# A change to a kernel

A Trainium2 kernel in raw Bass. Each change is traced through the code before it is run; then its result is given, and at the end why.

## The inputs

From the reference program:

~~~python
kernel_name = 'mk_decoder_preln_d1_seqx_r4_f9e012'
~~~

The reference program's inputs, by name, type and shape:

~~~text
x: float32 [1, 2048, 256]
ctx_1024: float32 [1, 1601, 256]
mask_BxSxS2_bf1: bool [1, 2048, 1601]
L0_attn_Wq: float32 [256, 256]
L0_attn_bq: float32 [256]
L0_attn_Wv: float32 [256, 256]
L0_attn_bv: float32 [256]
L0_attn_anomaly_matrix: float32 [256, 256]
L0_xattn_Wq: float32 [256, 256]
L0_xattn_Wkv: float32 [256, 512]
L0_xattn_Wo: float32 [256, 256]
L0_ffn_W1: float32 [4, 256, 1024]
L0_ffn_b1: float32 [4, 1024]
L0_ffn_W2: float32 [4, 1024, 256]
L0_ffn_b2: float32 [4, 256]
L0_ffn_Wg: float32 [256, 4]
L0_ffn_bg: float32 [4]
~~~

## The kernel

This version passes the check below. Parts that the changes do not touch are left out, as marked.

~~~python
from contextlib import ExitStack
import numpy as np
import concourse.bass as bass
from concourse import mybir
ALU = mybir.AluOpType
ACT = mybir.ActivationFunctionType
AX = mybir.AxisListType
F32 = mybir.dt.float32
F32R = mybir.dt.float32r
F16 = mybir.dt.float16
BF16 = mybir.dt.bfloat16
U8 = mybir.dt.uint8
I32 = mybir.dt.int32
U32 = mybir.dt.uint32
P = 128
N = 2048
D = 256
C = D // P
T = N // P
M = 1601
H = 4
HD = D // H
KB = 402
# ... lines 24 to 26 left out
NB = N // 512
E = 4
DF = 1024
FC = DF // P
EPS = 1e-5
PAD_BIAS = -3.38e38
MAX_CAP = 3.0e38
MASKED = 3.4e38
REGION = N + P
SPARE = E * REGION
REC = D + 4
# ... lines 38 to 43 stand in the diff
WE = 2 * C * DF
NG = -(-MC // 4)
XG = [range(4 * g, min(4 * g + 4, MC)) for g in range(NG)]
BANKS = {("x", 2, 2): 0, ("x", 2, 3): 1, ("xn",): 2, ("x", 3, 0): 0, ("xq",): 2, ("qs",): 2,
         ("x", 3, 1): 1, ("x", 3, 2): 2, ("s", 0): 0, ("x", 3, 3): 1, ("s", 1): 2, ("s", 2): 0,
         ("sum",): 2, ("s", 3): 0, ("o",): 1, ("x", 0, 0): 0, ("wo",): 1, ("x", 0, 1): 1,
         ("x", 0, 2): 0, ("x", 0, 3): 2, ("x", 1, 0): 1, ("x", 1, 1): 0, ("x3",): 2, ("x", 1, 2): 1,
         ("gate",): 2, ("x", 1, 3): 0, ("x", 2, 0): 1, ("x", 2, 1): 2, ("rank",): 0}
# ... lines 52 to 57 left out
def build(nc, io):
    with ExitStack() as ctx:
        emit(nc, io, ctx)
def emit(nc, io, ctx):
    def sb(name, shape, dt, on=None):
        return (on or ctx).enter_context(nc.sbuf_tensor(name, shape, dt))
    def sem(name):
        return ctx.enter_context(nc.semaphore(name))
# ... lines 66 to 69 left out
    scores = ctx.enter_context(nc.psum_tensor("scores", [P, 4, 512], F32))
    flip = ctx.enter_context(nc.psum_tensor("flip", [P, 3, 512], F32))
    self_out = flip[:, 2, :]
    cross_out = ctx.enter_context(nc.psum_tensor("cross_out", [P, 512], F32))
    ident = sb("ident", [P, P], F32)
    barrier = sb("barrier", [P, 4], F32)
    below = sb("below", [P, P], BF16)
    ones = sb("ones", [P, P], BF16)
    minus_half = sb("minus_half", [P, T], F32)
    plus_half = sb("plus_half", [P, T], F32)
    token = sb("token", [P, 1], F32)
    expert_w = sb("expert_w", [P, E], F32)
# ... lines 82 to 87 stand in the diff
    wo_cross = sb("wo_cross", [P, 2, C, D], F32R)
    region_base = sb("region_base", [P, E], F32)
    lane = sb("lane", [P, 1], F32)
    sixteenth = sb("sixteenth", [P, T], F32)
    block_no = sb("block_no", [P, 2, BLOCKS], F32)
    count = sb("count", [P, E], F32)
    over = sb("over", [P, E, T], F32)
    need = sb("need", [P, E], F32)
# ... lines 96 to 102 left out
    b1_row = sb("b1_row", [P, E * DF], F32, ffn)
    b2_row = sb("b2_row", [P, E * D], F32, ffn)
# ... lines 105 to 107 left out
    hidden = sb("hidden", [P, DF], F32, ffn)
    ht = sb("ht", [P, 2, FC, P], F32R, ffn)
    base_f = sb("base_f", [P, D], F32, ffn)
    out_f = sb("out_f", [P, 2, D], F32, ffn)
    who = sb("who", [P, RING, 1], U32, ffn)
    bs_f = sb("bs_f", [P, 6], F32, ffn)
    mv_f = sb("mv_f", [P, 2], F32, ffn)
    rs_f = sb("rs_f", [P, 2], F32, ffn)
# ... lines 116 to 122 stand in the diff
    biases_loaded = sem("biases_loaded")
    pro = ExitStack()
    w_raw = sb("w_raw", [P, 3, C, D], F32, pro)
    w_self = sb("w_self", [P, 3, 2, C, D], F32R, pro)
    x_all = sb("x_all", [P, T, D], F32, pro)
# ... lines 128 to 133 stand in the diff
    rstd_pro = sb("rstd_pro", [P, T], F32, pro)
    std_pro = sb("std_pro", [P, T], F32, pro)
    norm_eps = sb("norm_eps", [P, T], F32, pro)
    norm_inv = sb("norm_inv", [P, T], F32, pro)
    row_scale = sb("row_scale", [P, T], F32, pro)
    bq_col = sb("bq_col", [P, C], F32, pro)
    bv_row = sb("bv_row", [P, D], F32, pro)
    pro.close()
    keys_cross = sb("keys_cross", [P, 2, H, MP], F32R, keep)
    vals_cross = sb("vals_cross", [P, MC, H, 2, HD], F16, keep)
    pro2 = ExitStack()
    w2_raw = sb("w2_raw", [P, 4, C, D], F32, pro2)
    wk_dup = sb("wk_dup", [P, 2, C, H, 2, HD], F32R, pro2)
    wv_cross = sb("wv_cross", [P, 2, C, D], F32R, pro2)
    ctx_raw = sb("ctx_raw", [P, C, KB], F32, pro2)
    ctx_t = sb("ctx_t", [P, 2, C, MP], F32R, pro2)
    v_f32 = sb("v_f32", [P, MC, D], F32, pro2)
    v_max = sb("v_max", [P, 2, 4], F32, pro2)
    v_top = sb("v_top", [P, 2], F32, pro2)
    pro2.close()
# ... lines 154 to 161 stand in the diff
    mask_bias = sb("mask_bias", [P, MP], BF16, loop)
    exp_cross = sb("exp_cross", [P, 2, MP], F32, loop)
    ps_cross = sb("ps_cross", [P, 4, 2, 512], F16, loop)
    x1 = sb("x1", [P, D], F32, loop)
    x1_old = sb("x1_old", [P, D], F32, loop)
    xn = sb("xn", [P, D], F32, loop)
    xt = sb("xt", [P, 2, C, P], F32R, loop)
    qs = sb("qs", [P, H, 2, HD], F32R, loop)
# ... lines 170 to 209 left out
    pro_q_ready = sem("pro_q_ready")
    pro_q_hi = sem("pro_q_hi")
    pro_q_lo = sem("pro_q_lo")
    pro_u_ready = sem("pro_u_ready")
    u_hi_ready = sem("u_hi_ready")
    u_lo_ready = sem("u_lo_ready")
    u_stored = sem("u_stored")
# ... lines 217 to 222 stand in the diff
    cross_w_hi = sem("cross_w_hi")
    cross_w_lo = sem("cross_w_lo")
    ctx_loaded = sem("ctx_loaded")
    ctx_hi = sem("ctx_hi")
    ctx_lo = sem("ctx_lo")
    cross_k_ready = sem("cross_k_ready")
    cross_k_hi = sem("cross_k_hi")
# ... lines 230 to 234 left out
    norm_step = sem("norm_step")
# ... lines 236 to 316 left out
    b_loaded = sem("b_loaded")
# ... lines 318 to 337 left out
    def bank(use):
        return BANKS[use]
    GROUPS = N // 512
# ... lines 341 to 361 left out
    def _(sp):
        x_rows = io["x"].rearrange("(t p) d -> p t d", p=P)
        sp.dma_start(x_all[:, 0:4, :], x_rows[:, 0:4, :]).then_inc(x_rows_loaded[0], 16)
        for n, w in enumerate(("WqT", "WvT", "AT")):
            sp.dma_start(w_raw[:, n, :, :], io[w].rearrange("(c p) n -> p c n", p=P)).then_inc(self_w_loaded, 16)
        for g in range(1, 4):
            sp.dma_start(x_all[:, 4 * g:4 * g + 4, :], x_rows[:, 4 * g:4 * g + 4, :]).then_inc(x_rows_loaded[g], 16)
        sp.dma_start(bq_col[:, :], io["bq"].rearrange("(c p) -> p c", p=P), allow_slow_non_contiguous=True).then_inc(biases_loaded, 16)
        sp.dma_start(bv_row[:, :], bass.AP(io["bv"].tensor, 0, [[0, P], [1, D]])).then_inc(biases_loaded, 16)
        sp.dma_start(bg_row[:, :], bass.AP(io["bg"].tensor, 0, [[0, P], [1, E]])).then_inc(biases_loaded, 16)
        sp.dma_start(wg[:, :, :], io["Wg"].rearrange("(c p) e -> p c e", p=P)).then_inc(biases_loaded, 16)
        wkv = io["Wkv"].rearrange("(c p) n -> p c n", p=P)
        sp.dma_start(w2_raw[:, 0, :, :], wkv[:, :, 0:D]).then_inc(cross_w_loaded, 16)
        sp.dma_start(w2_raw[:, 1, :, :], wkv[:, :, D:2 * D]).then_inc(cross_w_loaded, 16)
        sp.dma_start(w2_raw[:, 2, :, :], io["xWq"].rearrange("(c p) n -> p c n", p=P)).then_inc(cross_w_loaded, 16)
        sp.dma_start(w2_raw[:, 3, :, :], io["Wo"].rearrange("(c p) n -> p c n", p=P)).then_inc(cross_w_loaded, 16)
# ... lines 378 to 381 left out
        ctx_v = io["ctxT"].rearrange("(c p) m -> p c m", p=P)
# ... lines 383 to 392 left out
        def loads_a(t):
            sp.dma_start(u_tile[:, :, :].bitcast(F32), u_dram[bass.ds(t, 1), :, :, :].rearrange("a p c s -> p (a c) s")).then_inc(u_loaded, 16)
        def loads_x(t):
            sp.dma_start(x_tile[:, :], io["x"][bass.ds(t * P, P), :]).then_inc(x_loaded, 16)
        def loads_m(t):
            sp.dma_start(mask_tile[:, :], io["mask"][bass.ds(t * P, P), :]).then_inc(mask_loaded, 16)
        w1_pieces = io["W1"].rearrange("e (q r) (s f) -> (e q) (r s) f", q=4, s=2)
        w2_pieces = io["W2"].rearrange("e (q r p) d -> (e q) p r d", q=4, p=P)
        def load_piece(t):
            sp.dma_start(w_piece[:, 0, :].bitcast(F32), w1_pieces[bass.ds(t, 1), :, :].rearrange("a p f -> p (a f)")).then_inc(piece_loaded, 16)
            sp.dma_start(w_piece[:, 1, :].bitcast(F32).rearrange("p (r d) -> p r d", r=2),
                         w2_pieces[bass.ds(t, 1), :, :, :].rearrange("a p r d -> p (a r) d")).then_inc(piece_loaded, 16)
        def keep_piece(t):
            for part, held in ((0, w_high), (1, w_piece)):
                sp.dma_start(w1_dram[part, bass.ds(t, 1), :, :].rearrange("a p f -> p (a f)"), held[:, 0, :].bitcast(F32)).then_inc(piece_kept, 16)
                sp.dma_start(w2_dram[part, bass.ds(t, 1), :, :].rearrange("a p f -> p (a f)"), held[:, 1, :].bitcast(F32)).then_inc(piece_kept, 16)
# ... lines 409 to 411 left out
        def pad_block(t):
            sp.wait_ge(pads_out, 16 * t)
            sp.dma_start(regions[bass.ds(t, 1), :, :, :].rearrange("a p e c -> p (a e) c"),
# ... lines 415 to 450 left out
            for part in range(2):
                sp.dma_start(whole[:, part, :, :], w2_parts[part, e, :, :, :].rearrange("q p f -> p q f")).then_inc(w2_loaded, 16)
        pad_block(T)
        sp.wait_ge(piece_kept, 64 * T)
        sp.wait_ge(scores_ready, 4 * T)
        load_w1(0)
        load_w1(1)
# ... lines 458 to 470 stand in the diff
        sp.wait_ge(table_ready, 4)
        def load_rows(b, k):
            if k >= 1:
                sp.wait_ge(rows_loaded, 16 * b)
            row = sp.value_load(table[0:1, 0, bass.ds(b, 1)], min_val=0, max_val=XROWS - P)
            sp.dma_start(rows[:, k % RING, :], rows_dram[bass.ds(row, P), :]).then_inc(rows_loaded, 16)
        for b in range(2):
            load_rows(b, b)
# ... lines 479 to 487 left out
    def _(pool):
# ... lines 489 to 492 left out
        pool.memset(plus_half[:, :], 0.5).then_inc(constants_set, 1)
# ... lines 494 to 506 left out
                  allow_small_or_imprecise_dtypes=True).then_inc(constants_set, 1)
        pool.iota(block_no[:, 1, :], pattern=[[P, BLOCKS]], base=0, channel_multiplier=0,
                  allow_small_or_imprecise_dtypes=True).then_inc(constants_set, 1)
        pool.wait_ge(constants_set, 2)
        pool.affine_select(out=ident[:, :], in_=ident[:, :], compare_op=ALU.not_equal, fill=1.0, base=0,
                           pattern=[[-1, P]], channel_multiplier=1).then_inc(constants_set, 1)
        pool.affine_select(out=below[:, :], in_=below[:, :], compare_op=ALU.is_gt, fill=0.0, base=0,
                           pattern=[[1, P]], channel_multiplier=-1).then_inc(constants_set, 1)
# ... lines 515 to 520 stand in the diff
            pool.tensor_tensor(std_pro[:, cols], mv_pro[:, cols, 1], plus_half[:, cols], ALU.pow).then_inc(pro_powers, 1)
        pool.wait_ge(v_max_part, 4)
        pool.partition_all_reduce(v_max[:, 1, :], v_max[:, 0, :], P, bass.bass_isa.ReduceOp.max).then_inc(v_pool_step, 1)
        pool.wait_ge(prologue_done, 3)
        pool.memset(mask_bias[:, M:MP], PAD_BIAS).then_inc(padding_set, 1)
        pool.memset(pads[:, :], 0.0).then_inc(padding_set, 1)
        pool.wait_ge(padding_set, 2)
        pool.memset(pads[:, D:REC], NOBODY).then_inc(padding_set, 1)
# ... lines 529 to 532 left out
        def body(j, k):
# ... lines 534 to 539 left out
            if b:
# ... lines 541 to 547 left out
                pool.tensor_scalar(mask_bias[:, 0:M], mask_tile[:, :], -1.0, MASKED, ALU.add, ALU.mult).wait_op(constants_set, CONSTANTS, "sem-ge").then_inc(bias_ready, 1)
            if a:
                if b:
                    pool.wait_ge(coef_step, 2 * j)
                pool.tensor_copy(norm_col[:, :], norms[:, bass.ds(j, 1)]).wait_op(constants_set, CONSTANTS, "sem-ge").then_inc(norm_ready, 1)
            if a:
                pool.wait_ge(piece_hi, j + 1)
                pool.wait_ge(self_max, j + 1)
                pool.tensor_tensor(w_piece[:, :, :], w_piece[:, :, :].bitcast(F32), w_high[:, :, :].bitcast(F32),
                                   ALU.subtract).then_inc(piece_lo, 1)
            if c:
                pool.wait_ge(stats3, 2 * (j - 1))
                pool.tensor_tensor(rs3[:, 1:2], rs3[:, 0:1], minus_half[:, 0:1], ALU.pow).then_inc(rstd3, 1)
            if a:
                pool.wait_ge(stats1, 2 * j + 2)
                pool.tensor_tensor(rs1[:, 1:2], rs1[:, 0:1], minus_half[:, 0:1], ALU.pow).then_inc(rstd1, 1)
            if c:
# ... lines 565 to 568 left out
                pool.tensor_scalar(token[:, :], token[:, :], float(P), 1.0, ALU.add, ALU.mult).wait_op(constants_set, CONSTANTS, "sem-ge").then_inc(token_next, 1)
# ... lines 570 to 572 left out
                pool.indirect_dma_start(out=rows_dram[:, :], out_offset=bass.IndirectOffsetOnAxis(ap=dest_i[:, 0:1], axis=0),
                                        in_=record[:, :], in_offset=None).wait_op(constants_set, CONSTANTS, "sem-ge").then_inc(routed, 16)
        run_pipeline(pool, body)
        last_row = pool.to_reg(N - 1)
        def blocks(b, k):
            def norm(b, k):
                pool.wait_ge(f_eps, b + 1)
                pool.tensor_tensor(rs_f[:, 1:2], rs_f[:, 0:1], minus_half[:, 0:1], ALU.pow).then_inc(f_rstd, 1)
# ... lines 581 to 589 left out
            if k >= 1:
# ... lines 591 to 594 left out
                pool.indirect_dma_start(out=io["out"][:, :],
                                        out_offset=bass.IndirectOffsetOnAxis(ap=who[:, (k - 1) % RING, 0:1], axis=0),
# ... lines 597 to 600 left out
    def _(pe):
        def three(out, lhs, rhs, first=True, last=True):
            n = 0
            for c in range(C):
                for a, b in ((0, 0), (0, 1), (1, 0)):
                    mm = pe.matmul(out, lhs(a, c), rhs(b, c), start=(n == 0 and first), stop=(n == 3 * C - 1 and last))
                    n += 1
            return mm
# ... lines 609 to 619 left out
        def flip_x_pro(g):
            for c in range(C):
# ... lines 622 to 624 left out
                for n in range(4):
                    tr = pe.transpose(flip[:, c, n * P:(n + 1) * P], x_all[:, 4 * g + n, c * P:(c + 1) * P], ident[:, :])
# ... lines 627 to 647 left out
        for m in range(MC):
# ... lines 649 to 654 left out
            three(flip[0:rows, m % 2, 0:D], lambda a, c: ctx_t[:, a, c, m * P:m * P + rows],
                  lambda b, c: wv_cross[:, b, c, :]).then_inc(cross_v_ready, 1)
        for g in range(4):
            for h in range(H):
                if g:
                    pe.wait_ge(cross_k_lo, H * (g - 1) + h + 1)
                elif h < 2:
# ... lines 662 to 667 left out
        def self_scores(j, k, n):
# ... lines 669 to 672 left out
            elif k == 1:
# ... lines 674 to 676 left out
        def self_flip(j, k, g):
            use = ("s", g)
            if g % 2 == 0:
                pe.wait_ge(self_exp, 2 * j + g // 2 + 1)
            for n in range(4):
                m = 4 * g + n
                tr = pe.transpose(flip[:, bank(use), n * P:(n + 1) * P], exp_self[:, m * P:(m + 1) * P], ident[:, :])
            tr.then_inc(self_flipped, 1)
        def self_values(j, k, g):
            pe.wait_ge(self_p_lo, 4 * j + g + 1)
# ... lines 687 to 693 stand in the diff
            if h == 0 and half == 0:
                pe.wait_ge(qt_ready, j)
            if h == 0 and k < T:
                pe.wait_ge(self_exp, 2 * j + half + 1)
            if h > 0 or k >= T:
                pe.wait_ge(cross_max_ready if half else cross_max_half, 4 * (j - 1) + h)
            for n in (2 * half, 2 * half + 1):
                for part in range(2):
                    mm = pe.matmul(scores[:, n, 0:KB], qt[:, h, :], keys_cross[:, part, h, n * KB:(n + 1) * KB],
                                   start=(part == 0), stop=(part == 1))
            mm.then_inc(cross_scores_ready, 1)
        def cross_flip(j, k, h, g):
# ... lines 706 to 709 left out
            for n, m in enumerate(XG[g]):
                rows = P if m < MC - 1 else MLAST
                tr = pe.transpose(flip[0:rows, bank(use), n * P:(n + 1) * P], exp_cross[:, h % 2, m * P:m * P + rows], ident[:, :])
            tr.then_inc(cross_flipped, 1)
        def cross_values(j, k, h, g):
# ... lines 715 to 718 left out
            for n, m in enumerate(XG[g]):
# ... lines 720 to 722 left out
                mm = pe.matmul(cross_out[:, h * P:h * P + HD], ps_cross[0:rows, g, 1, n * P:(n + 1) * P],
                               vals_cross[0:rows, m, h, 0, :], start=False, stop=(m == MC - 1), skip_group_check=True)
            mm.then_inc(cross_p_used, 1)
        def small(use, j, k, ready, value, filled, work):
            pe.wait_ge(ready, value)
            work(flip[:, bank(use), :]).then_inc(filled, 1)
# ... lines 729 to 738 left out
        def gate(out):
            for c in range(C):
                mm = pe.matmul(out[:, 0:E], x3t[:, c, :], wg[:, c, :], start=(c == 0), stop=(c == C - 1))
            return mm
# ... lines 743 to 745 left out
        def body(j, k):
# ... lines 747 to 796 left out
            if a:
                if k == 1:
                    pe.wait_ge(self_p_lo, 4 * j)
                elif k > 0:
# ... lines 801 to 806 left out
            if a:
                if k == 1:
                    pe.wait_ge(qt_ready, j)
                elif k > 0:
# ... lines 811 to 915 left out
        def blocks(b, k):
            if k == 0:
                flip_x(0, 0)
            if k >= 1:
                for n in range(2):
                    pe.wait_ge(f_gelu, 2 * (b - 1) + n + 1)
                    for c in range(4):
                        f = 4 * n + c
                        tr = pe.transpose(flip[:, n, c * P:(c + 1) * P], hidden[:, f * P:(f + 1) * P], ident[:, :])
                    tr.then_inc(f_h_flipped, 1)
            if k < BLOCKS:
                off = pe.value_load(table[0:1, 3, bass.ds(b, 1)], min_val=0, max_val=(E - 1) * WE)
# ... lines 928 to 931 left out
                for n in range(2):
                    three(scores[:, n, :], lambda a, c: xt_f[:, a, c, :],
                          lambda p, c: w1s[:, bass.ds(off + (p * C + c) * DF + n * 512, 512)]).then_inc(f_h, 1)
            if k < BLOCKS - 1:
                flip_x(b + 1, k + 1)
            if k >= 1:
                if k == 1:
                    pe.wait_ge(w2_loaded, 32 * E)
                off2 = pe.value_load(table[0:1, 3, bass.ds(b - 1, 1)], min_val=0, max_val=(E - 1) * WE)
                if k >= 2:
                    pe.wait_ge(f_out, b - 1)
                for f in range(FC):
                    if f % 4 == 0:
                        pe.wait_ge(f_ht_lo, 2 * (b - 1) + f // 4 + 1)
                    for a, p in ((0, 0), (0, 1), (1, 0)):
                        mm = pe.matmul(cross_out[:, 0:D], ht[:, a, f, :], w2s[:, bass.ds(off2 + (p * FC + f) * D, D)],
                                       start=(f == 0 and a == 0 and p == 0), stop=(f == FC - 1 and a == 1))
                mm.then_inc(f_y, 1)
        run_blocks(pe, blocks)
    @block.scalar
    def _(act):
        def copy(out, in_, **kw):
            return act.activation(out, in_, ACT.Copy, **kw)
        act.wait_ge(self_w_loaded, 16 * 3)
        for n in range(3):
            copy(w_self[:, n, 0, :, :], w_raw[:, n, :, :]).then_inc(self_w_hi, 1)
        def u_hi(g):
            for o in range(C):
# ... lines 960 to 963 left out
                act.activation(u_out[:, :, o, :], out[:, :].rearrange("p (t s) -> p t s", t=4), ACT.Copy,
                               scale=1.0 / 16.0).then_inc(u_hi_ready, 1)
        def xt_hi_pro(g):
            for c in range(C):
# ... lines 968 to 971 left out
                copy(xt_pro[:, g % 2, 0, c, :], flip[:, c, :]).then_inc(pro_xt_hi, 1)
        xt_hi_pro(0)
        act.wait_ge(biases_loaded, 64)
        for g in range(GROUPS):
            for o in range(C):
                act.wait_ge(pro_q_ready, C * g + o + 1)
                act.activation(keys_self[:, 0, o, g * 512:(g + 1) * 512], scores[:, o, :], ACT.Identity,
                               bias=bq_col[:, o:o + 1]).then_inc(pro_q_hi, 1)
            if g < GROUPS - 1:
# ... lines 981 to 987 stand in the diff
                for dup in range(2):
                    copy(wk_dup[:, 0, :, :, dup, :], w2_raw[:, 0, :, :].rearrange("p c (h d) -> p c h d", h=H)).then_inc(cross_w_hi, 1)
                for n, w in ((1, wv_cross), (2, wq_cross), (3, wo_cross)):
                    copy(w[:, 0, :, :], w2_raw[:, n, :, :]).then_inc(cross_w_hi, 1)
            act.wait_ge(ctx_loaded, 16 * (g + 1))
            act.wait_ge(v_scale_step, 1)
            copy(ctx_t[:, 0, :, g * KB:min((g + 1) * KB, M)], ctx_raw[:, :, 0:min(KB, M - g * KB)]).then_inc(ctx_hi, 1)
        for m in range(MC):
# ... lines 996 to 998 left out
            copy(v_f32[0:rows, m, :], flip[0:rows, m % 2, 0:D]).then_inc(cross_v_copied, 1)
        act.wait_ge(u_stored, 16 * GROUPS)
        act.wait_ge(u_lo_ready, C * GROUPS)
        act.wait_ge(pro_v_lo, 4 * GROUPS)
        for g in range(4):
            for h in range(H):
                act.wait_ge(cross_k_ready, H * g + h + 1)
                copy(keys_cross[:, 0, h, g * KB:(g + 1) * KB], scores[:, h, 0:KB]).then_inc(cross_k_hi, 1)
                if g >= 2:
                    for m in value_chunks(H * (g - 2) + h):
                        act.wait_ge(v_scale_step, 4)
                        act.activation(vals_cross[:, m, :, 0, :], v_f32[:, m, :].rearrange("p (h d) -> p h d", h=H), ACT.Copy,
                                       scale=v_scale[:, 0:1]).then_inc(cross_v_hi, 1)
        copy(barrier[:, 0:1], ident[:, 0:1]).then_inc(prologue_done, 1)
        act.wait_ge(prologue_done, 3)
        def piece_high(j):
            act.wait_ge(piece_loaded, 32 * (j + 1))
            copy(w_high[:, :, :], w_piece[:, :, :].bitcast(F32)).then_inc(piece_hi, 1)
        def cross_hi(j, k, h, g):
            use = ("x", h, g)
            t = j - stage_of(use)
            act.wait_ge(cross_flipped, 16 * t + 4 * h + g + 1)
            if h + g + k > 3 + 0:
                pass
            w = len(XG[g]) * P
            rows = P if g < NG - 1 else MLAST
            if not (k == 1 and h == 0):
                act.wait_ge(cross_p_used, 16 * t + 4 * h + g - 3)
# ... lines 1027 to 1037 stand in the diff
                cross_hi(j, k, 2, 2)
            if b:
                act.wait_ge(xn_flipped, j)
                copy(xt[:, 0, :, :], flip[:, bank(("xn",)), 0:D].rearrange("p (c s) -> p c s", c=C)).then_inc(xt_hi, 1)
            if c:
                cross_hi(j, k, 2, 3)
            if a:
                piece_high(j)
            if b:
# ... lines 1047 to 1049 left out
                copy(qs[:, :, 0, :], flip[:, bank(("xq",)), 0:D].rearrange("p (h d) -> p h d", h=H)).then_inc(qs_hi, 1)
            if c:
                cross_hi(j, k, 3, 0)
            if b:
# ... lines 1054 to 1056 left out
                act.activation(qt[:, :, :], flip[:, bank(("qs",)), :].rearrange("p (h s) -> p h s", h=H), ACT.Copy,
                               scale=HD ** -0.5).then_inc(qt_ready, 1)
# ... lines 1059 to 1077 left out
            if c:
                act.wait_ge(o_flipped, j - 1)
                copy(ot[:, 0, :, :], flip[:, bank(("o",)), 0:D].rearrange("p (c s) -> p c s", c=C)).then_inc(ot_hi, 1)
# ... lines 1081 to 1091 left out
            if c:
# ... lines 1093 to 1095 left out
                copy(x3t[:, :, :], flip[:, bank(("x3",)), 0:D].rearrange("p (c s) -> p c s", c=C)).then_inc(x3t_ready, 1)
# ... lines 1097 to 1106 left out
        def self_exps(j, k, half):
# ... lines 1108 to 1113 left out
            act.activation(exp_self[:, half * N // 2:(half + 1) * N // 2].rearrange("p (n s) -> p n s", n=NB // 2),
                           scores[:, banks, :], ACT.Exp, bias=sneg[:, 0:1],
                           accum_out=sden[:, half:half + 1]).then_inc(self_exp, 1)
        def cross_exp(j, k, h, half):
# ... lines 1118 to 1122 left out
            act.activation(exp_cross[:, h % 2, cols], exp_cross[:, h % 2, cols], ACT.Exp, bias=xneg[:, h % 2, 1:2],
                           scale=-1.0, accum_out=xden[:, half, h:h + 1]).then_inc(cross_exp_ready, 1)
        run_pipeline(act, body)
        copy(barrier[:, 0:1], ident[:, 0:1]).then_inc(attention_done, 1)
        act.wait_ge(attention_done, 3)
        def blocks(b, k):
            def x_hi_f(b):
                act.wait_ge(f_x_flipped, b + 1)
                copy(xt_f[:, 0, :, :], self_out[:, 0:D].rearrange("p (c s) -> p c s", c=C)).then_inc(f_xt_hi, 1)
# ... lines 1132 to 1137 left out
            if k >= 1:
                for n in range(2):
# ... lines 1140 to 1142 left out
                    copy(ht[:, 0, 4 * n:4 * n + 4, :], flip[:, n, :].rearrange("p (c s) -> p c s", c=4)).then_inc(f_ht_hi, 1)
# ... lines 1144 to 1151 left out
    def _(dve):
        def low(out, full, hi):
            return dve.tensor_tensor(out, full, hi, ALU.subtract)
        def statistics_pro(g):
# ... lines 1156 to 1163 left out
            dve.tensor_scalar(var_eps[:, 4 * g:4 * g + 4], mv_pro[:, 4 * g:4 * g + 4, 1], EPS, None, ALU.add).then_inc(pro_var_ready, 1)
        def scale_rows(g):
            cols = slice(4 * g, 4 * g + 4)
            dve.wait_ge(pro_powers, 2 * g + 2)
            dve.scalar_tensor_tensor(out=norms[:, cols], in0=rstd_pro[:, cols], scalar=float(D) ** 0.5, in1=std_pro[:, cols],
                                     op0=ALU.mult, op1=ALU.mult).then_inc(norm_step, 1)
            dve.wait_ge(norm_step, 4 * g + 1)
            dve.tensor_scalar(norm_eps[:, cols], norms[:, cols], 1e-9, None, ALU.add).then_inc(norm_step, 1)
            dve.wait_ge(norm_step, 4 * g + 2)
            dve.reciprocal(norm_inv[:, cols], norm_eps[:, cols]).then_inc(norm_step, 1)
            dve.wait_ge(norm_step, 4 * g + 3)
            dve.tensor_tensor(row_scale[:, cols], norm_inv[:, cols], rstd_pro[:, cols], ALU.mult).then_inc(norm_step, 1)
            dve.wait_ge(norm_step, 4 * g + 4)
            for t in range(4 * g, 4 * g + 4):
                dve.tensor_scalar(x_all[:, t, :], x_all[:, t, :], mv_pro[:, t, 0:1], row_scale[:, t:t + 1],
                                  ALU.subtract, ALU.mult).then_inc(rows_scaled, 1)
        def xt_lo_pro(g):
            for c in range(C):
                dve.wait_ge(pro_xt_hi, C * g + c + 1)
                low(xt_pro[:, g % 2, 1, c, :], flip[:, c, :], xt_pro[:, g % 2, 0, c, :].bitcast(F32)).then_inc(pro_xt_lo, 1)
        def u_lo(g):
            for o in range(C):
                dve.wait_ge(u_hi_ready, C * g + o + 1)
                out = self_out if o == 0 else cross_out
                dve.scalar_tensor_tensor(out=u_out[:, :, C + o, :], in0=out[:, :].rearrange("p (t s) -> p t s", t=4),
                                         scalar=1.0 / 16.0, in1=u_out[:, :, o, :].bitcast(F32), op0=ALU.mult,
                                         op1=ALU.subtract).then_inc(u_lo_ready, 1)
        dve.memset(ctx_t[:, :, :, M:MP].bitcast(F32), 0.0).then_inc(v_scale_step, 1)
        statistics_pro(0)
        for n in range(3):
            if n == 1:
                scale_rows(0)
            dve.wait_ge(self_w_hi, n + 1)
# ... lines 1197 to 1205 stand in the diff
                cols = slice(g * 512, (g + 1) * 512)
                dve.scalar_tensor_tensor(out=keys_self[:, 1, o, cols], in0=scores[:, o, :], scalar=bq_col[:, o:o + 1],
                                         in1=keys_self[:, 0, o, cols].bitcast(F32), op0=ALU.add,
                                         op1=ALU.subtract).then_inc(pro_q_lo, 1)
            if g < GROUPS - 1:
                xt_lo_pro(g + 1)
            if g < GROUPS - 2:
                statistics_pro(g + 2)
            for n in range(4):
                dve.wait_ge(pro_v_ready, 4 * g + n - n % 2 + 2)
                if 4 * g + n >= 2:
                    dve.wait_ge(pro_v_hi, 4 * g + n - 1)
                    dve.wait_ge(pro_v_lo, 4 * g + n - 1)
                dve.tensor_tensor(v_tmp[:, n % 2, :], scores[:, 2 + n // 2, (n % 2) * D:(n % 2 + 1) * D], bv_row[:, :],
                                  ALU.add).then_inc(pro_v_biased, 1)
                if n % 2:
# ... lines 1222 to 1229 stand in the diff
            if g == 0:
                for dup in range(2):
                    dve.wait_ge(cross_w_hi, dup + 1)
                    for c in range(C):
                        op = low(wk_dup[:, 1, c, :, dup, :], w2_raw[:, 0, c, :].rearrange("p (h d) -> p h d", h=H),
                                 wk_dup[:, 0, c, :, dup, :].bitcast(F32))
                    if dup:
                        op.then_inc(cross_w_lo, 1)
            if g == 1:
                for n, w in ((1, wv_cross), (2, wq_cross), (3, wo_cross)):
                    dve.wait_ge(cross_w_hi, 2 + n)
                    low(w[:, 1, :, :], w2_raw[:, n, :, :], w[:, 0, :, :].bitcast(F32)).then_inc(cross_w_lo, 1)
            dve.wait_ge(ctx_hi, g + 1)
            cols = slice(g * KB, min((g + 1) * KB, M))
            low(ctx_t[:, 1, :, cols], ctx_raw[:, :, 0:min(KB, M - g * KB)], ctx_t[:, 0, :, cols].bitcast(F32)).then_inc(ctx_lo, 1)
        dve.wait_ge(u_stored, 16 * GROUPS)
        for g in range(4):
            for h in range(H):
                if g == 0:
                    dve.wait_ge(cross_v_copied, MC)
                    dve.tensor_reduce(v_max[:, 0, h:h + 1], v_f32[:, MC * h // H:MC * (h + 1) // H, :], AX.XY, ALU.max,
                                      apply_absolute_value=True).then_inc(v_max_part, 1)
                dve.wait_ge(cross_k_hi, H * g + h + 1)
                cols = slice(g * KB, (g + 1) * KB)
                low(keys_cross[:, 1, h, cols], scores[:, h, 0:KB], keys_cross[:, 0, h, cols].bitcast(F32)).then_inc(cross_k_lo, 1)
                if g == 1 and h == H - 1:
                    dve.wait_ge(v_pool_step, 2)
                    dve.tensor_reduce(v_top[:, 0:1], v_max[:, 1, :], AX.X, ALU.max).then_inc(v_top_ready, 1)
                    dve.wait_ge(v_top_ready, 1)
                    dve.tensor_scalar(v_top[:, 1:2], v_top[:, 0:1], 1e-30, 1.0 / V_TOP, ALU.max, ALU.mult).then_inc(v_scale_step, 1)
                    dve.wait_ge(v_scale_step, 2)
                    dve.tensor_copy(v_scale[:, 1:2], v_top[:, 1:2]).then_inc(v_scale_step, 1)
                    dve.reciprocal(v_scale[:, 0:1], v_top[:, 1:2]).then_inc(v_scale_step, 1)
                if g >= 2:
                    for m in value_chunks(H * (g - 2) + h):
                        dve.wait_ge(cross_v_hi, m + 1)
                        dve.wait_ge(v_scale_step, 4)
# ... lines 1267 to 1272 stand in the diff
        dve.wait_ge(prologue_done, 3)
        def cross_lo(j, k, h, g):
            use = ("x", h, g)
            t = j - stage_of(use)
            w = len(XG[g]) * P
            rows = P if g < NG - 1 else MLAST
            dve.wait_ge(cross_p_hi, 16 * t + 4 * h + g + 1)
# ... lines 1280 to 1286 stand in the diff
        def cross_max(j, k, h, half):
            dve.wait_ge(cross_scores_ready, 8 * (j - 1) + 2 * h + half + 1)
            if half == 0:
                if h == 0:
                    dve.wait_ge(bias_ready, j)
                if h >= 2 or k >= 2:
                    dve.wait_ge(cross_flipped, 16 * (j - 1) + 4 * (h - 1))
            else:
                dve.wait_ge(cross_max_half, 4 * (j - 1) + h + 1)
            cols = slice(2 * half * KB, 2 * (half + 1) * KB)
            dve.tensor_tensor_reduce(exp_cross[:, h % 2, cols].rearrange("p (n s) -> p n s", n=2),
                                     scores[:, 2 * half:2 * half + 2, 0:KB],
                                     mask_bias[:, cols].rearrange("p (n s) -> p n s", n=2), -1.0,
                                     xneg[:, h % 2, 0:1] if half else MAX_CAP, ALU.add, ALU.min,
                                     xneg[:, h % 2, half:half + 1]).wait_op(constants_set, CONSTANTS, "sem-ge").then_inc(cross_max_ready if half else cross_max_half, 1)
        def body(j, k):
# ... lines 1303 to 1307 left out
            if b:
                dve.wait_ge(xt_hi, j)
                low(xt[:, 1, :, :], flip[:, bank(("xn",)), 0:D].rearrange("p (c s) -> p c s", c=C),
# ... lines 1311 to 1316 left out
            if b:
                dve.wait_ge(qs_hi, j)
                low(qs[:, :, 1, :], flip[:, bank(("xq",)), 0:D].rearrange("p (h d) -> p h d", h=H),
                    qs[:, :, 0, :].bitcast(F32)).then_inc(qs_lo, 1)
            if a:
                part_max(j, k, 3)
                dve.wait_ge(max_part, 4 * j + 4)
                dve.tensor_reduce(sneg[:, 0:1], smax[:, :], AX.X, ALU.max, negate=True).then_inc(self_max, 1)
# ... lines 1325 to 1336 left out
            if c:
                dve.wait_ge(cross_exp_ready, 8 * (j - 1))
                dve.tensor_tensor(xcoef[:, 2, :], xden[:, 0, :], xden[:, 1, :], ALU.add).then_inc(o_step, 1)
                dve.wait_ge(o_step, 3 * (j - 1) - 2)
                dve.reciprocal(xcoef[:, 0, :], xcoef[:, 2, :]).then_inc(o_step, 1)
                dve.wait_ge(o_step, 3 * (j - 1) - 1)
                dve.tensor_scalar(xcoef[:, 1, :], xcoef[:, 0, :], v_scale[:, 1:2], None, ALU.mult).then_inc(o_step, 1)
# ... lines 1344 to 1347 left out
            if c:
                dve.wait_ge(cross_p_used, 16 * (j - 1))
                dve.tensor_reduce(o_tile[:, :, :], cross_out[:, :].rearrange("p (h two d) -> p h d two", h=H, two=2),
                                  AX.X, ALU.add).then_inc(o_summed, 1)
                dve.wait_ge(o_step, 3 * (j - 1))
                dve.wait_ge(o_summed, j - 1)
                dve.tensor_tensor(o_tile[:, :, :], o_tile[:, :, :],
                                  xcoef[:, 1, :].unsqueeze(2).broadcast_to([P, H, HD]), ALU.mult).then_inc(o_ready, 1)
# ... lines 1356 to 1359 left out
            if c:
                dve.wait_ge(ot_hi, j - 1)
                low(ot[:, 1, :, :], flip[:, bank(("o",)), 0:D].rearrange("p (c s) -> p c s", c=C),
                    ot[:, 0, :, :].bitcast(F32)).then_inc(ot_lo, 1)
            if a:
                dve.wait_ge(self_exp, 2 * j + 2)
                dve.tensor_tensor(ssum[:, :], sden[:, 0:1], sden[:, 1:2], ALU.add).then_inc(sum_ready, 1)
                dve.wait_ge(sum_ready, j + 1)
                dve.reciprocal(scoef[:, 0:1], ssum[:, :]).then_inc(coef_step, 1)
                dve.wait_ge(coef_step, 2 * j + 1)
                dve.wait_ge(norm_ready, j + 1)
                dve.tensor_tensor(scoef[:, 1:2], scoef[:, 0:1], norm_col[:, :], ALU.mult).then_inc(coef_step, 1)
            if b:
                cross_max(j, k, 1, 1)
            if c:
                dve.wait_ge(wo_ready, j - 1)
                dve.wait_ge(record_filled, j - 1)
                dve.tensor_tensor(record[:, 0:D], flip[:, bank(("wo",)), 0:D], record[:, 0:D], ALU.add).then_inc(x2_ready, 1)
# ... lines 1378 to 1382 left out
                dve.tensor_scalar(rs3[:, 0:1], mv3[:, 1:2], EPS, None, ALU.add).then_inc(stats3, 1)
            if b:
                cross_lo(j, k, 0, 0)
            if a:
# ... lines 1387 to 1391 left out
                dve.scalar_tensor_tensor(out=x1[:, :], in0=self_out[:, 0:D], scalar=scoef[:, 1:2], in1=x_tile[:, :],
                                         op0=ALU.mult, op1=ALU.add).then_inc(x1_ready, 1)
            if c:
                dve.wait_ge(rstd3, j - 1)
                dve.tensor_scalar(xn3[:, :], record[:, 0:D], mv3[:, 0:1], rs3[:, 1:2], ALU.subtract,
                                  ALU.mult).then_inc(xn3_ready, 1)
# ... lines 1398 to 1429 left out
            if a:
                dve.wait_ge(mean1, j + 1)
                dve.tensor_scalar(rs1[:, 0:1], mv1[:, 1:2], EPS, None, ALU.add).then_inc(stats1, 1)
            if b:
                cross_lo(j, k, 2, 1)
            if a:
                dve.wait_ge(rstd1, j + 1)
                dve.tensor_scalar(xn[:, :], x1[:, :], mv1[:, 0:1], rs1[:, 1:2], ALU.subtract, ALU.mult).then_inc(xn_ready, 1)
            if c:
                destination(j, k)
        def gates(j, k, part):
            def after(n):
                dve.wait_ge(gate_step, 6 * (j - 2) + n)
            if part == 0:
                dve.wait_ge(gate_ready, j - 1)
                dve.tensor_tensor(logits[:, :], flip[:, bank(("gate",)), 0:E], bg_row[:, :], ALU.add).then_inc(logits_ready, 1)
                dve.wait_ge(logits_ready, j - 1)
                dve.tensor_reduce(gsc[:, 0, 0:1], logits[:, :], AX.X, ALU.max).then_inc(gate_step, 1)
            elif part == 1:
                after(1)
                dve.scalar_tensor_tensor(out=gsc[:, 1, :], in0=logits[:, :], scalar=gsc[:, 0, 0:1], in1=expert_w[:, :],
                                         op0=ALU.is_equal, op1=ALU.mult).then_inc(gate_step, 1)
                after(2)
                dve.tensor_reduce(gsc[:, 2, 0:1], gsc[:, 1, :], AX.X, ALU.max).then_inc(gate_step, 1)
            else:
                after(3)
                dve.tensor_scalar(gsc[:, 3, 0:1], gsc[:, 2, 0:1], 0.0, float(E), ALU.is_equal, ALU.mult).then_inc(gate_step, 1)
                after(4)
                dve.tensor_tensor(gsc[:, 4, 0:1], gsc[:, 3, 0:1], gsc[:, 2, 0:1], ALU.add).then_inc(gate_step, 1)
# ... lines 1459 to 1464 left out
        def ranks(j, k):
            dve.wait_ge(rank_ready, j - 1)
            dve.tensor_tensor(rank_e[:, :], flip[:, bank(("rank",)), 0:E], seen[:, :], ALU.add).then_inc(rank_added, 1)
            dve.wait_ge(rank_added, j - 1)
            dve.tensor_tensor(seen[:, :], flip[:, bank(("rank",)), E:2 * E], seen[:, :], ALU.add).then_inc(rank_used, 1)
        def destination(j, k):
            dve.tensor_tensor_reduce(gsc[:, 5, :], rank_e[:, :], onehot[:, :], 1.0, 0.0, ALU.mult, ALU.add,
# ... lines 1472 to 1483 left out
        step(dve.tensor_tensor(count[:, :], seen[:, :], region_base[:, :], ALU.subtract))
        step(dve.tensor_tensor(over[:, :, :], count[:, :].unsqueeze(2).broadcast_to([P, E, T]), sixteenth[:, :].unsqueeze(1).broadcast_to([P, E, T]), ALU.is_gt))
        step(dve.tensor_reduce(need[:, :], over[:, :, :], AX.X, ALU.add))
        step(dve.tensor_copy(ends[:, 0:1], need[:, 0:1]))
        for e in range(1, E):
            step(dve.tensor_tensor(ends[:, e:e + 1], ends[:, e - 1:e], need[:, e:e + 1], ALU.add))
        step(dve.tensor_tensor(past[:, :, :], block_no[:, 0, :].unsqueeze(2).broadcast_to([P, BLOCKS, E]),
                               ends[:, :].unsqueeze(1).broadcast_to([P, BLOCKS, E]), ALU.is_ge))
        step(dve.tensor_reduce(tab[:, 0, :], past[:, :, :], AX.X, ALU.add))
        step(dve.tensor_tensor(past[:, :, :], past[:, :, :], need[:, :].unsqueeze(1).broadcast_to([P, BLOCKS, E]), ALU.mult))
        step(dve.tensor_reduce(tab[:, 1, :], past[:, :, :], AX.X, ALU.add))
        step(dve.scalar_tensor_tensor(out=tab[:, 2, :], in0=tab[:, 0, :], scalar=float(REGION), in1=block_no[:, 1, :],
                                      op0=ALU.mult, op1=ALU.add))
        step(dve.scalar_tensor_tensor(out=tab[:, 3, :], in0=tab[:, 1, :], scalar=-float(P), in1=tab[:, 2, :],
                                      op0=ALU.mult, op1=ALU.add))
        dve.tensor_copy(table[:, 0, :], tab[:, 3, :]).then_inc(table_ready, 1)
        for n, width in ((1, DF), (2, D), (3, WE)):
            step(dve.tensor_scalar(tab[:, 3 + n, :], tab[:, 0, :], float(E - 1), float(width), ALU.min, ALU.mult))
# ... lines 1502 to 1504 left out
        dve.wait_ge(b_loaded, 32)
        def statistics(b, k):
# ... lines 1507 to 1517 left out
            dve.tensor_scalar(rs_f[:, 0:1], mv_f[:, 1:2], EPS, None, ALU.add).then_inc(f_eps, 1)
        def normalise(b, k):
# ... lines 1520 to 1522 left out
            dve.tensor_scalar(xn_f[:, :], rows[:, k % RING, 0:D], mv_f[:, 0:1], rs_f[:, 1:2], ALU.subtract,
                              ALU.mult).then_inc(f_xn, 1)
        def blocks(b, k):
            def x_lo_f(b):
                dve.wait_ge(f_xt_hi, b + 1)
                low(xt_f[:, 1, :, :], self_out[:, 0:D].rearrange("p (c s) -> p c s", c=C),
# ... lines 1529 to 1535 left out
            if k >= 1:
                for n in range(2):
                    dve.wait_ge(f_ht_hi, 2 * (b - 1) + n + 1)
                    low(ht[:, 1, 4 * n:4 * n + 4, :], flip[:, n, :].rearrange("p (c s) -> p c s", c=4),
                        ht[:, 0, 4 * n:4 * n + 4, :].bitcast(F32)).then_inc(f_ht_lo, 1)
            if k < BLOCKS:
                off = dve.value_load(table[0:1, 1, bass.ds(b, 1)], min_val=0, max_val=(E - 1) * DF)
                for n in range(2):
# ... lines 1544 to 1546 left out
                    dve.tensor_tensor(hidden[:, n * 512:(n + 1) * 512], scores[:, n, :],
                                      b1_row[:, bass.ds(off + n * 512, 512)], ALU.add).then_inc(f_bias, 1)
# ... lines 1549 to 1554 left out
            if k >= 1:
                off2 = dve.value_load(table[0:1, 2, bass.ds(b - 1, 1)], min_val=0, max_val=(E - 1) * D)
                if k >= 2:
                    dve.wait_ge(f_out, b - 1)
                dve.tensor_tensor(base_f[:, :], rows[:, (k - 1) % RING, 0:D], b2_row[:, bass.ds(off2, D)],
                                  ALU.add).then_inc(f_base, 1)
# ... lines 1561 to 1564 left out
                dve.tensor_tensor(out_f[:, (k - 1) % 2, :], cross_out[:, 0:D], base_f[:, :], ALU.add).then_inc(f_out, 1)
        run_blocks(dve, blocks)
def kernel(**inputs):
# ... lines 1568 to 1573 left out
    laid_out = {
# ... lines 1575 to 1588 left out
        "b1": array("L0_ffn_b1"),
        "W2": array("L0_ffn_W2"),
        "b2": array("L0_ffn_b2"),
    }
    nc = _bacc.Bacc("TRN2", target_bir_lowering=False, num_devices=1)
    arrays, io = {}, {}
    for name, a in laid_out.items():
        arrays[name] = _np.ascontiguousarray(a)
        io[name] = nc.dram_tensor(name, arrays[name].shape, _mybir.dt.from_np(arrays[name].dtype), kind="ExternalInput").ap()
    io["out"] = nc.dram_tensor("out", (N, D), F32, kind="ExternalOutput").ap()
    build(nc, io)
    r = _run(nc, [arrays], core_ids=[0])
    return r.results[0]["out"].reshape(1, N, D)
~~~

## The check

Each version is built for the chip and then run in the instruction-level simulator with its race detector on. The run must end, and the outputs must be finite and agree with the reference within bounds. A version can fail by a data race, a semaphore race, a deadlock, NaN or inf, wrong values, a read of memory that it has not written, or a refusal by the build. The simulator fills memory that was never written with NaN and refuses most reads of bytes that still belong to an earlier tile.

## Change 1, to the kernel above

~~~diff
--- before.py
+++ after.py
@@ -38,6 +38,8 @@
 BLOCKS = T + E - 1
 XROWS = SPARE + E * P
 V_TOP = 4096.0
+SELF_TOP = 16384.0
+P_TOP = 16384.0
 XHALF = 2 * 512
 RING = 4
 NOBODY = 65536.0
@@ -82,6 +84,7 @@
     seen = sb("seen", [P, E], F32)
     norms = sb("norms", [P, T], F32)
     v_scale = sb("v_scale", [P, 2], F32)
+    self_scale = sb("self_scale", [P, 2], F32)
     bg_row = sb("bg_row", [P, E], F32)
     wg = sb("wg", [P, C, E], F32)
     wq_cross = sb("wq_cross", [P, 2, C, D], F32R)
@@ -116,7 +119,9 @@
     ffn.close()
     keep = ctx.enter_context(ExitStack())
     keys_self = sb("keys_self", [P, 2, C, N], F32R, keep)
-    vals_self = sb("vals_self", [P, T, 2, D], F32R, keep)
+    vals_self = sb("vals_self", [P, T, 2, D], F16, keep)
+    exp_self = sb("exp_self", [P, N], F32, keep)
+    ps_self = sb("ps_self", [P, 4, 2, 512], F16, keep)
     constants_set = sem("constants_set")
     s_wload = [sem(f"s_wload{i}") for i in range(8)]
     x_rows_loaded = [sem(f"x_rows_loaded{g}") for g in range(4)]
@@ -128,6 +133,7 @@
     xt_pro = sb("xt_pro", [P, 2, 2, C, 512], F32R, pro)
     u_out = sb("u_out", [P, 4, 2 * C, P], F32R, pro)
     v_tmp = sb("v_tmp", [P, 2, D], F32, pro)
+    v_bound = sb("v_bound", [P, 6], F32, pro)
     stats_pro = sb("stats_pro", [P, T, 6], F32, pro)
     mv_pro = sb("mv_pro", [P, T, 2], F32, pro)
     var_eps = sb("var_eps", [P, T], F32, pro)
@@ -154,8 +160,6 @@
     loop = ExitStack()
     u_tile = sb("u_tile", [P, 2 * C, P], F32R, loop)
     x_tile = sb("x_tile", [P, D], F32, loop)
-    exp_self = sb("exp_self", [P, N], F32, loop)
-    ps_self = sb("ps_self", [P, 3, 2, 512], F32R, loop)
     w_piece = sb("w_piece", [P, 2, 512], F32R, loop)
     w_high = sb("w_high", [P, 2, 512], F32R, loop)
     mask_tile = sb("mask_tile", [P, M], U8, loop)
@@ -217,6 +221,9 @@
     pro_v_ready = sem("pro_v_ready")
     pro_v_biased = sem("pro_v_biased")
     pro_v_hi = sem("pro_v_hi")
+    bound_step = sem("bound_step")
+    bound_summed = sem("bound_summed")
+    self_scale_step = sem("self_scale_step")
     pro_v_lo = sem("pro_v_lo")
     prologue_done = sem("prologue_done")
     cross_w_loaded = sem("cross_w_loaded")
@@ -458,13 +465,13 @@
         sp.wait_ge(x1_ready, T)
         load_w1(2)
         load_w1(3)
-        sp.dma_start(b1_row[:, :], bass.AP(io["b1"].tensor, 0, [[0, P], [1, E * DF]])).then_inc(b_loaded, 16)
-        sp.dma_start(b2_row[:, :], bass.AP(io["b2"].tensor, 0, [[0, P], [1, E * D]])).then_inc(b_loaded, 16)
         sp.wait_ge(cross_scores_ready, 8 * T)
         for e in range(E - 1):
             load_w2(e)
         sp.wait_ge(cross_p_used, 16 * T)
         load_w2(E - 1)
+        sp.dma_start(b1_row[:, :], bass.AP(io["b1"].tensor, 0, [[0, P], [1, E * DF]])).then_inc(b_loaded, 16)
+        sp.dma_start(b2_row[:, :], bass.AP(io["b2"].tensor, 0, [[0, P], [1, E * D]])).then_inc(b_loaded, 16)
         sp.wait_ge(spare_stored, 16 * E)
         sp.wait_ge(pads_out, 16 * (T + 1))
         sp.wait_ge(routed, 16 * T)
@@ -515,6 +522,11 @@
         pool.memset(v_f32[:, MC - 1, :], 0.0).then_inc(v_pool_step, 1)
         pool.wait_ge(constants_set, CONSTANTS)
         for g in range(4):
+            if g == 1:
+                pool.wait_ge(bound_step, 1)
+                pool.partition_all_reduce(v_bound[:, 1:2], v_bound[:, 0:1], P, bass.bass_isa.ReduceOp.add).then_inc(bound_summed, 1)
+                pool.wait_ge(bound_summed, 1)
+                pool.tensor_tensor(v_bound[:, 2:3], v_bound[:, 1:2], plus_half[:, 0:1], ALU.pow).then_inc(bound_summed, 1)
             cols = slice(4 * g, 4 * g + 4)
             pool.wait_ge(pro_var_ready, g + 1)
             pool.tensor_tensor(rstd_pro[:, cols], var_eps[:, cols], minus_half[:, cols], ALU.pow).then_inc(pro_powers, 1)
@@ -687,7 +699,7 @@
             for n in range(4):
                 m = 4 * g + n
                 for a, b in ((0, 0), (0, 1), (1, 0)):
-                    mm = pe.matmul(self_out[:, 0:D], ps_self[:, g % 3, a, n * P:(n + 1) * P], vals_self[:, m, b, :],
+                    mm = pe.matmul(self_out[:, 0:D], ps_self[:, g, a, n * P:(n + 1) * P], vals_self[:, m, b, :],
                                    start=(m == 0 and a == 0 and b == 0), stop=(m == T - 1 and a == 1))
             mm.then_inc(self_p_used, 1)
         def cross_scores(j, k, h, half):
@@ -981,7 +993,9 @@
                 xt_hi_pro(g + 1)
             for n in range(4):
                 act.wait_ge(pro_v_biased, 4 * g + n + 1)
-                copy(vals_self[:, 4 * g + n, 0, :], v_tmp[:, n % 2, :]).then_inc(pro_v_hi, 1)
+                act.wait_ge(self_scale_step, 2)
+                act.activation(vals_self[:, 4 * g + n, 0, :], v_tmp[:, n % 2, :], ACT.Copy,
+                               scale=self_scale[:, 0:1]).then_inc(pro_v_hi, 1)
             u_hi(g)
             if g == 0:
                 act.wait_ge(cross_w_loaded, 64)
@@ -1027,11 +1041,9 @@
             copy(ps_cross[0:rows, g, 0, 0:w], flip[0:rows, bank(use), 0:w]).then_inc(cross_p_hi, 1)
         def self_hi(j, k, g):
             act.wait_ge(self_flipped, 4 * j + g + 1)
-            if g == 3:
-                act.wait_ge(self_p_used, 4 * j + 1)
-            elif k >= 1:
-                act.wait_ge(self_p_used, 4 * j if g == 0 else 4 * j + g - 3)
-            copy(ps_self[:, g % 3, 0, :], flip[:, bank(("s", g)), :]).then_inc(self_p_hi, 1)
+            if k >= 1:
+                act.wait_ge(self_p_used, 4 * j + g - 3)
+            copy(ps_self[:, g, 0, :], flip[:, bank(("s", g)), :], scale=P_TOP).then_inc(self_p_hi, 1)
         def body(j, k):
             a, b, c = k < T, 1 <= k <= T, k >= 2
             if c:
@@ -1197,9 +1209,22 @@
             low(w_self[:, n, 1, :, :], w_raw[:, n, :, :], w_self[:, n, 0, :, :].bitcast(F32)).then_inc(self_w_lo, 1)
             if n == 1:
                 xt_lo_pro(0)
+                dve.tensor_tensor_reduce(v_tmp[:, :, :].rearrange("p c n -> p (c n)"), w_raw[:, 1, :, :].rearrange("p c n -> p (c n)"),
+                                         w_raw[:, 1, :, :].rearrange("p c n -> p (c n)"), 1.0, 0.0, ALU.mult, ALU.add,
+                                         v_bound[:, 0:1]).then_inc(bound_step, 1)
                 statistics_pro(1)
         scale_rows(1)
         dve.wait_ge(biases_loaded, 64)
+        dve.tensor_reduce(v_bound[:, 3:4], bv_row[:, :], AX.X, ALU.max, apply_absolute_value=True).then_inc(bound_step, 1)
+        dve.wait_ge(bound_step, 2)
+        dve.wait_ge(bound_summed, 2)
+        dve.tensor_tensor(v_bound[:, 4:5], v_bound[:, 2:3], v_bound[:, 3:4], ALU.add).then_inc(bound_step, 1)
+        dve.wait_ge(bound_step, 3)
+        dve.tensor_scalar(v_bound[:, 5:6], v_bound[:, 4:5], 1e-30, 1.0 / SELF_TOP, ALU.max, ALU.mult).then_inc(bound_step, 1)
+        dve.wait_ge(bound_step, 4)
+        dve.reciprocal(self_scale[:, 0:1], v_bound[:, 5:6]).then_inc(self_scale_step, 1)
+        dve.tensor_scalar(self_scale[:, 1:2], v_bound[:, 5:6], 1.0 / P_TOP, None, ALU.mult).then_inc(self_scale_step, 1)
+        dve.wait_ge(self_scale_step, 2)
         for g in range(GROUPS):
             for o in range(C):
                 dve.wait_ge(pro_q_hi, C * g + o + 1)
@@ -1222,8 +1247,9 @@
                     for m in (n - 1, n):
                         dve.wait_ge(pro_v_hi, 4 * g + m + 1)
                         dve.wait_ge(pro_v_biased, 4 * g + m + 1)
-                        low(vals_self[:, 4 * g + m, 1, :], v_tmp[:, m % 2, :],
-                            vals_self[:, 4 * g + m, 0, :].bitcast(F32)).then_inc(pro_v_lo, 1)
+                        dve.scalar_tensor_tensor(out=vals_self[:, 4 * g + m, 1, :], in0=v_tmp[:, m % 2, :], scalar=self_scale[:, 0:1],
+                                                 in1=vals_self[:, 4 * g + m, 0, :], op0=ALU.mult,
+                                                 op1=ALU.subtract).then_inc(pro_v_lo, 1)
             if g < GROUPS - 2:
                 scale_rows(g + 2)
             u_lo(g)
@@ -1267,6 +1293,9 @@
                         dve.scalar_tensor_tensor(out=vals_cross[:, m, :, 1, :], in0=v_f32[:, m, :].rearrange("p (h d) -> p h d", h=H),
                                                  scalar=v_scale[:, 0:1], in1=vals_cross[:, m, :, 0, :], op0=ALU.mult,
                                                  op1=ALU.subtract).then_inc(cross_v_lo, 1)
+        dve.wait_ge(norm_step, 16)
+        dve.tensor_scalar(norms[:, :], norms[:, :], self_scale[:, 1:2], None, ALU.mult).then_inc(norm_step, 1)
+        dve.wait_ge(norm_step, 17)
         dve.wait_ge(cross_v_lo, MC)
         dve.wait_ge(cross_k_lo, 4 * H)
         dve.tensor_copy(barrier[:, 1:2], ident[:, 0:1]).then_inc(prologue_done, 2)
@@ -1280,7 +1309,8 @@
             low(ps_cross[0:rows, g, 1, 0:w], flip[0:rows, bank(use), 0:w], ps_cross[0:rows, g, 0, 0:w]).then_inc(cross_p_lo, 1)
         def self_lo(j, k, g):
             dve.wait_ge(self_p_hi, 4 * j + g + 1)
-            low(ps_self[:, g % 3, 1, :], flip[:, bank(("s", g)), :], ps_self[:, g % 3, 0, :].bitcast(F32)).then_inc(self_p_lo, 1)
+            dve.scalar_tensor_tensor(out=ps_self[:, g, 1, :], in0=flip[:, bank(("s", g)), :], scalar=P_TOP,
+                                     in1=ps_self[:, g, 0, :], op0=ALU.mult, op1=ALU.subtract).then_inc(self_p_lo, 1)
         def part_max(j, k, n):
             dve.wait_ge(scores_ready, 4 * j + n + 1)
             dve.tensor_reduce(smax[:, n:n + 1], scores[:, n, :], AX.X, ALU.max).then_inc(max_part, 1)
~~~

### Trace

1. Diff in order.
 - Constants `SELF_TOP`, `P_TOP` = 16384.
 - New permanent `self_scale` [P,2].
 - `vals_self` F32R to F16. `exp_self` and `ps_self` move from `loop` to `keep`, and `ps_self` goes from 3 F32R slots to 4 F16 slots.
 - New `v_bound` [P,6] in `pro`.
 - New semaphores `bound_step`, `bound_summed`, `self_scale_step`.
 - SP: b1/b2 loads move behind `cross_p_used` 16*T.
 - Pool: all-reduce and pow at g == 1.
 - PE: slot `g % 3` becomes `g`.
 - ACT: scaled V copy; `self_hi` has a new wait and `scale=P_TOP`.
 - DVE: square sum, bound chain, scaled low halves of V and P, and `norms` multiplied once.

2. Space in `keep`. Before: `keys_self` 2*2*2048*4 = 32768 and `vals_self` 16*2*256*4 = 32768, total 65536. After: 32768 + 16384 + `exp_self` 8192 + `ps_self` 4*2*512*2 = 8192, again 65536. Everything behind keeps its base, and `loop` shrinks by 8192 + 12288 = 20480.

3. Does the longer `pro` run into `pro2`, whose `w2_raw` is loaded with no printed wait? From the `pro` base: 6144+12288+16384+16384+8192+2048 = 61440, then `v_bound` 24, stats 384, mv 128, six columns of 64 = 384, bq 8, bv 1024: about 63400. `pro2` starts after `keys_cross` (at least 2*4*1608*4 = 51456) and `vals_cross` (13*4*2*64*2 = 13312), so at 64768 or later. The gap is over 1300 bytes.

4. `v_bound` lies at offset 61440, under `vals_cross` (from 51456). ACT writes `vals_cross` long after waiting `self_scale_step` 2, which both readers of `v_bound[:, 5:6]` must raise. The Pool accesses come before `bound_summed` 2, which DVE awaited before those readers. Ordered.

5. FFN overlay on `keep`. `w1s` and `w2s` are not printed; `WE` = 4096 elements per expert suggests 65536 bytes each, in which case `w1s` covers `keep`'s first part. Experts 0 and 1 fall on `keys_self`, after `scores_ready` 4*T. Experts 2 and 3 fall on `vals_self`, `exp_self`, `ps_self`, after `x1_ready` T. x1 needs the last self matmul, hence all transposes out of `exp_self` and all reads of `ps_self`. That order suffices.

6. b1/b2. With that layout they occupy 131072..151552. `loop` starts near 130304: `u_tile` to 132352, `x_tile` to 133376, `w_piece` to 137472, `w_high` to 141568, `mask_tile` to about 143.2K, `mask_bias` to about 146.4K, `exp_cross` to about 159.3K. So the targets now include cross buffers still busy at `x1_ready`. The loads moved behind `cross_p_used` 16*T: the last cross transposes have then read `exp_cross`, and the last `cross_max` has read `mask_bias`. `w_piece` and `w_high` are covered by `sp.wait_ge(piece_kept, 64 * T)`. DVE still waits `b_loaded` 32, and nothing SP waits for beforehand depends on b1.

7. Later FFN buffers (`rows`, `hidden`, `ht`) also land 20480 bytes further along the loop's list. `rows` is loaded after `routed` 16*T. The DVE writes there that are printed follow data from those rows, and ACT passes `attention_done`. The calls of the loop loads are left out, so their prologue gate cannot be read.

8. Ring of `ps_self`. Slot g in trip j was last read in trip j-1, when `self_p_used` reached 4(j-1)+g+1 = 4j+g-3. For j=1: g=0 waits 1, g=3 waits 4. For j=15, g=2: 59, which is trip 14's third. Trip 0 has no predecessor, and k = 0 skips. DVE's `self_lo` follows `self_p_hi`, inheriting the order. PE waits `self_p_lo` 4j+g+1 and reads slot g.

9. What did the removed stronger waits (4j, 4j+1) protect besides `ps_self`? ACT overwriting `exp_self` needs `self_flipped` 4j, and `self_hi` g=3 of the prior trip waited for exactly that. `self_out` is bank 2, shared with ("s", 1); its guard would be on PE, in body lines left out and untouched. ACT's wait added no order to PE's first values group. Nothing printed is exposed.

10. Prologue by hand, for a cycle. DVE: statistics(0), `self_w_hi` 1, scale_rows(0) waits `pro_powers` 2, from Pool g=0, before Pool's new wait. Then low(1), xt_lo_pro(0), square sum gives `bound_step` 1, statistics(1), low(2), scale_rows(1) waits `pro_powers` 4. Pool at g=1 waits `bound_step` 1 (met), reduces, raises 1, waits it, pow raises 2, then waits `pro_var_ready` 2. No cycle. DVE then reaches `bound_step` 2, 3, 4 with a wait for each dependent step, and `self_scale_step` 2. ACT waits that only after `pro_v_biased`, which DVE raises after it.

11. Semaphore counts. Every increment of `bound_step` comes from DVE, a strict FIFO by the Trainium skill's TensorE page, so Pool's wait for 1 is met by the square sum. `bound_summed` is all Pool's, the second serial to the first. The wait between all-reduce and pow also meets the GPSIMD page's rule about partitions another core wrote. Norm steps are 4 per group, 16 after four groups; the new op waits 16, raises 17, and precedes DVE's `prologue_done`.

12. Scratch `v_tmp` is 2*256 = 512 columns, matching `w_raw[:, 1]` flattened (2*256). The first biased V write comes after `bound_step` 2, so the overwrite is ordered. `w_raw` is visible through `self_w_hi`, which ACT raised after `self_w_loaded` 48. `bv_row` is read after `biases_loaded` 64.

13. Scale. `row_scale` = rstd/(norm+1e-9) with norm = sqrt(D)*std*rstd makes rows of length at most 1. So |v| ≤ Frobenius norm of Wv plus max|bv|: exactly the bound, the same on every partition. Scaled V stays at or below 16384 and scaled P near 16384, under half's 65504. Typical V is about bound/256, scaled near 64; the half pair keeps about 22 bits, and P loses only values below roughly 2^-38. Products up to 2.7e8 times 2048 fit fp32.

14. Undoing: PSUM holds sum(p*P_TOP*v*SELF_TOP/bound); `norms` gains bound/(SELF_TOP*P_TOP). `sden` comes from unscaled `exp_self`. The result cancels exactly in formula. Pool's `norm_col` reads `norms` in the loop only, after `prologue_done`. Could another reader want unscaled norms? None is printed after the multiplication.

15. Operands. F16 with F16 in the matmul, as in `cross_values`; ACT Copy with a pointer scale, as for `vals_cross`; DVE has one PSUM input and an SBUF F16 second input; Pool touches SBUF only. `tensor_tensor_reduce` keeps the argument order of `destination`. `ReduceOp.add` is a new member beside `max`; the Trainium skill does not say whether a [P,1] form is restricted.

16. Weighing. No fault follows from the printed lines. The riskiest access is the b1/b2 load over `exp_cross` and `mask_bias`, closed by `sp.wait_ge(cross_p_used, 16 * T)`. Remaining doubt lies in omitted loop-load gates and the new reduce. The forecast is that the version should pass.

Verdict before the run: it passes the check (chance of passing: 85 in 100).

### Result

The version passed the check. It also gave the right result on a Trainium2 chip.

## Why change 1 passed

A near version failed with a data race:

~~~text
RaceCondition: Single-core race (core 0)
WRITE(b1_row) without proper synchronization with prior op READ(mask_bias) which is DVE instruction #1268, but this WRITE is only synchronized with DVE instructions through #1262. The current op is SDMA packets on HWDGE queue of SP (qSPDynamicHW) engines 0,1,2,3,4,5,6,7,8,9,10,11,12,13,14,15 (#192 on engine 0).
[cut]
~~~

From that version to this one:

~~~diff
--- before.py
+++ after.py
@@ -466,6 +466,4 @@
         load_w1(2)
         load_w1(3)
-        sp.dma_start(b1_row[:, :], bass.AP(io["b1"].tensor, 0, [[0, P], [1, E * DF]])).then_inc(b_loaded, 16)
-        sp.dma_start(b2_row[:, :], bass.AP(io["b2"].tensor, 0, [[0, P], [1, E * D]])).then_inc(b_loaded, 16)
         sp.wait_ge(cross_scores_ready, 8 * T)
         for e in range(E - 1):
@@ -473,4 +471,6 @@
         sp.wait_ge(cross_p_used, 16 * T)
         load_w2(E - 1)
+        sp.dma_start(b1_row[:, :], bass.AP(io["b1"].tensor, 0, [[0, P], [1, E * DF]])).then_inc(b_loaded, 16)
+        sp.dma_start(b2_row[:, :], bass.AP(io["b2"].tensor, 0, [[0, P], [1, E * D]])).then_inc(b_loaded, 16)
         sp.wait_ge(spare_stored, 16 * E)
         sp.wait_ge(pads_out, 16 * (T + 1))
~~~

The riskiest point is the memory `loop` gives up. `vals_self` at F16 frees 16384 bytes, `exp_self` and `ps_self` take them in `keep`, and `loop` loses 8192 + 12288 = 20480 bytes, so `mask_bias` and most of what follows sit that much lower. If `w1s` and `w2s` (not printed) take 65536 bytes each, `b1_row` covers about 131072 to 147456 and `mask_bias` ends near 146.4K.

The near version issued the b1 load after only `sp.wait_ge(x1_ready, T)`. That orders DVE up to the last x1, while `cross_max` calls still follow: token tile 15's come one pipeline trip later, and some of tile 14's probably stand after x1 in the same trip (those lines are left out), which would fit a read only six instructions past #1262. The message names `WRITE(b1_row)` against DVE #1268's read of `mask_bias`, synchronized only through #1262; that read is likely a `cross_max`.

Here both loads follow `sp.wait_ge(cross_p_used, 16 * T)`. The last cross values matmul needs the last P halves, which need the exponentials and hence the last `cross_max`. So every read of `mask_bias` and `exp_cross` is finished. In the kernel before the change the loads stood at the early place too; there the layout protected them, with `mask_bias` about 20480 bytes higher and beyond `b2_row`. The deciding rule comes from the code and the message: an overlaying write must be ordered after every earlier access, read or write, of the bytes it covers.

The trace in hindsight. The forecast was right. Step 6 decided it: it recomputed the overlay, named `mask_bias` and `exp_cross` among the buffers newly under the b1/b2 target, and closed them with `cross_p_used` 16*T. The near version's message confirms that overlap for `mask_bias`; it does not speak of `exp_cross`. Steps 5 and 6 rested on a guessed size for `w1s` and `w2s`. Step 7 left the gate of the loop loads open, and step 9 left the guard of bank 2 to omitted PE lines. Step 15 doubted `ReduceOp.add` on a [P,1] operand; the build, the simulator and the chip run all accepted it.

To carry over. When a dtype change or a buffer moved between overlaid scopes shifts a layout, recompute which later-phase buffers cover which earlier ones, and check that each overlaying DMA waits for the last reader of its new bytes, not of its old ones.
